# A change to a kernel

A Trainium2 kernel in raw Bass. Each change is traced through the code before it is run; then its result is given, and at the end why.

## The inputs

From the reference program:

~~~python
kernel_name = 'mk_adj_ffn_d1_adj_r2_1f863c'
_drawn_inputs = setup_inputs
def setup_inputs(seed: int=0):
    np.random.seed(seed)
    _w = jnp.asarray
    def _rec_inputs():
        import jax
        import jax.numpy as jnp
        _gk = jax.random.key(seed)
        x = -0.0002928 + 1 * jax.random.normal(jax.random.fold_in(_gk, 1), (32, 256, 256), jnp.float32)
        _a = jax.random.bernoulli(jax.random.fold_in(_gk, 2), 0.0625, (256, 256))
        adj = _a.astype(jnp.int32)
        return (x, adj)
    x, adj = _rec_inputs()
    def _L0_gnn_setup():
        import jax, jax.numpy as jnp
        import numpy as np
        D_MODEL = 256
        NUM_HEADS = 8
        D_HEAD = D_MODEL // NUM_HEADS
        B, N = (4, 1024)
        key = jax.random.key(seed)
        ks = jax.random.split(key, 10)
        s = 1.0 / np.sqrt(D_MODEL)
        inp = {'h': jax.random.normal(ks[0], (B, N, D_MODEL), dtype=jnp.float32), 'adj': jax.random.randint(ks[1], (N, N), 0, 2, dtype=jnp.int32), 'Wq': jax.random.uniform(ks[2], (D_MODEL, D_MODEL), jnp.float32, -s, s), 'bq': jax.random.uniform(ks[3], (D_MODEL,), jnp.float32, -s, s), 'Wk': jax.random.uniform(ks[4], (D_MODEL, D_MODEL), jnp.float32, -s, s), 'bk': jax.random.uniform(ks[5], (D_MODEL,), jnp.float32, -s, s), 'Wv': jax.random.uniform(ks[6], (D_MODEL, D_MODEL), jnp.float32, -s, s), 'bv': jax.random.uniform(ks[7], (D_MODEL,), jnp.float32, -s, s), 'Wo': jax.random.uniform(ks[8], (D_MODEL, D_MODEL), jnp.float32, -s, s), 'bo': jax.random.uniform(ks[9], (D_MODEL,), jnp.float32, -s, s)}
        return inp
    _L0_gnn_all = _L0_gnn_setup()
    _L0_gnn_in = {k: v for k, v in _L0_gnn_all.items() if k in ('Wq', 'bq', 'Wk', 'bk', 'Wv', 'bv', 'Wo', 'bo')}
    del _L0_gnn_all
    def _L0_ffn_setup():
        import jax, jax.numpy as jnp
        import numpy as np
        NEXPERTS = 16
        key = jax.random.key(seed)
        k1, k2, k3, k4 = jax.random.split(key, 4)
        B, S, D = (4, 1024, 256)
        E, Sets, F = (16, 4, 32)
        scale = 0.02
        return {'x': jax.random.normal(k1, (B, S, D), dtype=jnp.float32), 'controller': jax.random.normal(k2, (D, E, Sets), dtype=jnp.float32) * scale, 'f1': jax.random.normal(k3, (D, E, Sets, F), dtype=jnp.float32) * scale, 'f2': jax.random.normal(k4, (E, Sets, F, D), dtype=jnp.float32) * scale}
    _L0_ffn_all = _L0_ffn_setup()
    _L0_ffn_in = {k: v for k, v in _L0_ffn_all.items() if k in ('controller', 'f1', 'f2')}
    del _L0_ffn_all
    return {'x': x, 'adj': adj, 'L0_gnn_Wq': _L0_gnn_in['Wq'], 'L0_gnn_bq': _L0_gnn_in['bq'], 'L0_gnn_Wk': _L0_gnn_in['Wk'], 'L0_gnn_bk': _L0_gnn_in['bk'], 'L0_gnn_Wv': _L0_gnn_in['Wv'], 'L0_gnn_bv': _L0_gnn_in['bv'], 'L0_gnn_Wo': _L0_gnn_in['Wo'], 'L0_gnn_bo': _L0_gnn_in['bo'], 'L0_ffn_controller': _L0_ffn_in['controller'], 'L0_ffn_f1': _L0_ffn_in['f1'], 'L0_ffn_f2': _L0_ffn_in['f2']}
def setup_inputs(seed=0):
    import zlib
    import numpy as np
    out = dict(_drawn_inputs(seed))
    spreads = {}
    factors = {'L0_gnn_bq': 28.886, 'L0_gnn_bk': 64.0, 'L0_gnn_bv': 2.804}
    for name, (base, spread) in spreads.items():
        noise = np.random.default_rng([zlib.crc32(name.encode()), seed]).standard_normal(out[name].shape)
        drawn = base * np.exp(spread * noise) if base else spread * noise
        out[name] = jnp.asarray(drawn.astype(out[name].dtype))
    for name, factor in factors.items():
        out[name] = (out[name] * factor).astype(out[name].dtype)
    return out
~~~

## The kernel

This version passes the check below. Parts that the changes do not touch are left out, as marked.

~~~python
from contextlib import ExitStack
import numpy as np
# ... lines 3 to 8 stand in the diff
ACT = mybir.ActivationFunctionType
AX = mybir.AxisListType
P = 128
HEADS = 8
EPS = 1e-5
MASKED = -3.0e38
T = 16
def gnn_moe_kernel(nc, x, adj, Wq, bq, Wk, bk, Wv, bv, Wo, bo, controller, f1, f2, out):
    B, N, D = x.shape
    DH = D // HEADS
    KT = D // P
    QT = N // P
    G = HEADS * DH // P
    HPG = P // DH
    PAIRS = HEADS // 2
    SCALE = float(1.0 / np.sqrt(DH))
    TILES = B * N // P
    ES = controller.shape[1] * controller.shape[2]
    F = f1.shape[3]
    CT = 16
    CHUNKS = TILES // CT
    UT = 4
    UNITS = CT // UT
    GPT = P // T
    CG = CT * GPT
# ... lines 34 to 40 left out
    def by_expert(c, tile):
        first = c * CG + GPT * tile
        rows = slice(first, first + GPT) if isinstance(c, int) else bass.ds(first, GPT)
        return scratch[rows, :].rearrange("(c two) (e d) -> (two e) c d", two=2, d=D)
    xt = x.rearrange("b (t p) d -> p (b t) d", p=P)
    ot = out.rearrange("b (t p) d -> p (b t) d", p=P)
    with ExitStack() as ctx:
        def sb(name, shape, dt=F32):
            return ctx.enter_context(nc.sbuf_tensor(name, shape, dt))
        def sem(name):
            return ctx.enter_context(nc.semaphore(name))
        X1 = sb("X1", [P, TILES, D])
        f1s = sb("f1s", [P, KT, ES, F])
        f2s = sb("f2s", [P, QUADS, D])
        ctl = sb("ctl", [P, KT, 2, ES])
        tie = sb("tie", [P, 1, T])
        ident = sb("ident", [P, P])
# ... lines 58 to 113 stand in the diff
        Ob = bank[6]
        M = (bank[7], bank[3])
        w_in = sem("w_in")
        ffn_in = sem("ffn_in")
        x_in = [sem("x_in0"), sem("x_in1")]
        consts = sem("consts")
        zeroed = sem("zeroed")
        setup_dve = sem("setup_dve")
        wt_ready = sem("wt_ready")
        wt_saved = sem("wt_saved")
        dve_chain = sem("dve_chain")
        act_chain = sem("act_chain")
        ln_done = sem("ln_done")
        bo_added = sem("bo_added")
# ... lines 128 to 133 stand in the diff
        exp_done = sem("exp_done")
        pt_ready = sem("pt_ready")
        pt_dve = sem("pt_dve")
# ... lines 137 to 139 left out
        rbc_ready, rbc_saved = sem("rbc_ready"), sem("rbc_saved")
        onorm_done = sem("onorm_done")
        wo_ready = sem("wo_ready")
        res_done = sem("res_done")
# ... lines 144 to 161 left out
        def wait(eng, s, value):
            if isinstance(value, int) and value <= 0:
                return
            eng.wait_ge(s, value)
        def batches(eng, body):
            body(0, 0, False)
            body(1, 1, False)
            with eng.Fori(1, B // 2 - 1) as i:
                for par in range(2):
# ... lines 171 to 176 stand in the diff
            t, k = divmod(m, 2)
            tile = u * UT + t
            src = bank[4 + (8 * u + m) % 3][:, :].rearrange("p (g e) -> p g e", e=ES)
            return copy(XS[:, k, :, GPT * tile:GPT * tile + GPT].rearrange("p e g -> p g e"), src)
        def one_hot_block(half, j):
            r = slice(32 * j, 32 * j + 32)
            return (permBD[r, half, :, j, :],
                    bank[3][r, half * 2 * P:(half + 1) * 2 * P].rearrange("p (t e) -> p t e", t=2))
        def inner_block(q, j):
            r = slice(32 * j, 32 * j + 32)
# ... lines 187 to 204 stand in the diff
            sp.dma_start(f2s[:, :, :], f2.rearrange("e s f d -> (e s f) d").rearrange("(q p) d -> p q d", p=P))\
              .then_inc(ffn_in, 16)
            def move(c, q):
                n = c * QUADS + q
                wait(sp, st_dve, n + 1)
                wait(sp, st_act, n + 1)
                for j in range(4):
                    sp.dma_start(by_group(c, q, j), stage[32 * j:32 * j + 32, q % 2, :, :]).then_inc(moved[q % 2], 16)
            def gather(c, tile):
                if tile < 2:
                    for m in moved:
                        wait(sp, m, (c + 1) * (QUADS // 2) * 64)
                else:
                    wait(sp, sc_ready, c * (CT // 2) + tile // 2)
                sp.dma_start(XR[:, tile % 2, :, :], by_expert(c, tile)).then_inc(gathered[tile % 2], 16)
            def store(c, s):
                n = c * (CT // 2) + s
                wait(sp, fin_done, n + 1)
                tiles = slice(2 * n, 2 * n + 2) if isinstance(n, int) else bass.ds(n * 2, 2)
                sp.dma_start(ot[:, tiles, :], X1[:, tiles, :]).then_inc(out_done, 16)
            with sp.Fori(0, CHUNKS) as c:
                for q in range(QUADS):
                    move(c, q)
                for s in range(CT // 2):
# ... lines 229 to 232 left out
                store(c, CT // 2 - 1)
            sp.wait_ge(out_done, CHUNKS * (CT // 2) * 16)
        @block.gpsimd
        def _(pool):
            nc.gpsimd.memset(ident[:, :], 0.0).then_inc(consts, 1)
            nc.gpsimd.memset(identb[:, :], 0.0).then_inc(consts, 1)
            pool.wait_ge(consts, 2)
# ... lines 240 to 246 stand in the diff
            values = np.linspace(0.0, 1e-6, T).astype(np.float32)
            for t in range(T):
                nc.gpsimd.memset(tie[:, 0, t:t + 1], float(values[t])).then_inc(zeroed, 1)
# ... lines 250 to 256 stand in the diff
                n = c * UNITS + u
                wait(pool, perm_done, n + 1)
                wait(pool, sc_ready, (c - 1) * (CT // 2) + 2 * u + 2)
                nc.gpsimd.tensor_tensor(permT[:, u * UT * P:(u + 1) * UT * P], one[:, u % 2, :], one[:, u % 2, :],
                                        ALU.mult).then_inc(kept, 1)
            for u in range(UNITS):
                keep(0, u)
            with pool.Fori(1, CHUNKS) as c:
                for u in range(UNITS):
                    keep(c, u)
        @block.tensor
        def _(pe):
# ... lines 269 to 287 stand in the diff
                for g in range(G):
                    for k in range(KT):
                        last = nc.tensor.matmul(m[:, g * N:g * N + N], WT[:, w, k, g * P:g * P + P], hT[:, k, :],
                                                start=(k == 0), stop=(k == KT - 1))
# ... lines 292 to 321 stand in the diff
                    o = h - 2
                    bb, o = (b, o) if o >= 0 else (prev(b), o + 8)
                    if o % 4 == 3:
# ... lines 325 to 327 left out
                    for k in range(QT):
                        for t in range(QT):
                            last = nc.tensor.transpose(PTb[h % 2][:, k * N + t * P:k * N + t * P + P],
                                                       Ps[:, pr % 2, t, h % 2, k * P:k * P + P], ident[:, :])
                    last.then_inc(pt_ready, 1)
            def pv(b, par, g):
                wait(pe, pt_dve, b * 6 + 3 * g + 3)
                wait(pe, pt_act, b * 2 + g + 1)
                if g == 0:
                    wait(pe, onorm_done, b)
                    wait(pe, v_saved, b + 1)
                for k in range(QT):
                    for j in range(HPG):
                        h = g * HPG + j
                        last = nc.tensor.matmul(Ob[32 * j:32 * j + 32, g * N:g * N + N],
                                                Vs[:, par, k, h * DH:h * DH + DH], PTs[:, h, k * N:k * N + N],
                                                start=(k == 0), stop=(k == QT - 1))
                last.then_inc(pv_ready, 1)
# ... lines 346 to 352 stand in the diff
                                                   rexp[:, t, g * P:g * P + P], ident[:, :])
                last.then_inc(rbc_ready, 1)
            def o_project(b):
                wait(pe, onorm_done, b + 1)
                wait(pe, rbc_saved, b + 1)
                for t in range(QT):
                    for g in range(G):
                        last = nc.tensor.matmul(M[0][:, t * D:t * D + D], OT[:, g, t * P:t * P + P], WT[:, 3, g, :],
                                                start=(g == 0), stop=(g == G - 1))
                last.then_inc(wo_ready, 1)
# ... lines 363 to 390 stand in the diff
            pv(B - 1, 1, 1)
# ... lines 392 to 398 stand in the diff
                for k in range(KT):
                    for t in range(UT):
                        last = nc.tensor.transpose(bank[k][:, t * P:t * P + P],
                                                   h2[:, par, t, k * P:k * P + P], ident[:, :])
                last.then_inc(h2T_ready, 1)
            def logits(n):
                wait(pe, h2T_saved, n + 1)
                wait(pe, perm_done, n)
                for k in range(KT):
                    last = nc.tensor.matmul(bank[2][:, :], ctl[:, k, :, :], h2T[:, k, :],
                                            start=(k == 0), stop=(k == KT - 1))
# ... lines 410 to 418 left out
            def select(c, u, t):
# ... lines 420 to 423 left out
                for k in range(KT):
# ... lines 425 to 431 left out
                    nc.tensor.matmul(bank[4 + m % 3][:, :], h2[:, u % 2, t, k * P:k * P + P],
                                     permBD[:, half, t % 2, :, :], start=True, stop=True).then_inc(sel_ready, 1)
# ... lines 434 to 455 left out
            def scatter(c, s):
# ... lines 457 to 461 left out
                for tt in range(2):
                    wait(pe, gathered[tt], (n + 1) * 16)
                    for j in range(4):
                        pr = (2 * s + tt) * 4 + j
# ... lines 466 to 506 left out
            for s in range(CT // 2):
                scatter(CHUNKS - 1, s)
        @block.scalar
        def _(act):
            for t, b in ((bqs, bq), (bks, bk)):
                act.dma_start(t[:, :], b.rearrange("(g p) -> p g", p=P), allow_slow_non_contiguous=True).then_inc(w_in, 16)
            act.dma_start(bvb[:, :, :], bv.partition_broadcast(P).unsqueeze(1).broadcast_to([P, 2, D])).then_inc(w_in, 16)
            act.dma_start(bob[:, :, :], bo.partition_broadcast(P).unsqueeze(1).broadcast_to([P, 2, D])).then_inc(w_in, 16)
            act.wait_ge(w_in, 16 * 9)
# ... lines 516 to 541 stand in the diff
                else:
                    wait(act, pt_ready, b * 8 + 2 * (pr - 2) + 2)
                if pr == 0:
                    wait(act, rexp_done, b)
                for t in range(QT):
                    wait(act, max_done, b * 8 + 2 * pr + t + 1)
                    for h in range(2):
                        last = nc.scalar.activation(Ps[:, pr % 2, t, h, :], S[(2 * pr + t) % 3][:, h * N:h * N + N],
                                                    ACT.Exp, bias=nmax[:, pr % 2, t, h:h + 1],
                                                    accum_out=sums[:, 2 * pr + h, t:t + 1])
                    last.then_inc(exp_done, 1)
            def save_pt(b, h):
                wait(act, pt_ready, b * 8 + h + 1)
                wait(act, pv_ready, 2 * b + h // 4 - 1)
# ... lines 556 to 581 stand in the diff
            def save_h2T(n):
                wait(act, h2T_ready, n + 1)
                wait(act, perm_done, n)
                for k in range(KT):
                    last = nc.scalar.copy(h2T[:, k, :], bank[k][:, :])
                last.then_inc(h2T_saved, 1)
            def save_one_hot(n, half):
                wait(act, pbt_ready, n + 1)
                wait(act, sel_ready, n * 8 - 4 + 4 * half)
                for j in (0, 1):
                    last = nc.scalar.copy(*one_hot_block(half, j))
                last.then_inc(pbd_act, 1)
            def save_selected(c, u, m):
                wait(act, sel_ready, (c * UNITS + u) * 8 + m + 1)
                copy_selected(nc.scalar.copy, u, m).then_inc(sel_act, 1)
# ... lines 597 to 608 left out
            def experts(c):
                def save_inner(q):
                    wait(act, in_ready, c * QUADS + q + 1)
                    wait(act, f2_ready, (c * QUADS + q) * 2 - 2)
                    for j in (0, 1):
                        dst, src = inner_block(q, j)
                        last = nc.scalar.activation(dst, src, ACT.Relu)
                    last.then_inc(in_act, 1)
                save_inner(0)
                for q in range(QUADS):
                    if q + 1 < QUADS:
                        save_inner(q + 1)
# ... lines 621 to 627 stand in the diff
            for u in range(UNITS):
                unit(0, u, True)
            experts(0)
            with act.Fori(1, CHUNKS - 1) as c:
# ... lines 632 to 638 left out
        def _(dve):
            chain = [0, 0]
            def link(ins):
                chain[1] += 1
                ins.then_inc(dve_chain, 1)
                dve.wait_ge(dve_chain, chain[0] + chain[1])
            dve.wait_ge(w_in, 16 * 9)
            link(nc.vector.tensor_scalar(adjf, adjs, 0, None, ALU.not_equal))
            link(nc.vector.tensor_reduce(nanv[:, 0, :], adjf, AX.X, ALU.max))
            link(nc.vector.reciprocal(nanv[:, 1, :], nanv[:, 0, :]))
            link(nc.vector.tensor_tensor(nanv[:, 1, :], nanv[:, 1, :], nanv[:, 0, :], ALU.mult))
# ... lines 650 to 684 stand in the diff
                                                   root[:, 1, t:t + 1], ALU.subtract, ALU.mult)
                last.then_inc(ln_done, 1)
            def save_v(b, par):
# ... lines 688 to 700 stand in the diff
                nc.vector.tensor_copy(PTs[:, h, :], PTb[h % 2][:, :]).then_inc(pt_dve, 1)
            def reciprocals(b):
                wait(dve, exp_done, b * 8 + 8)
                link(nc.vector.reciprocal(rsum[:, :, :], sums[:, :, :]))
                for t in range(QT):
                    last = nc.vector.tensor_scalar(
                        rexp[:, t, :].rearrange("p (h d) -> p h d", h=HEADS),
                        rsum[:, :, t:t + 1].broadcast_to([P, HEADS, DH]), nanv[:, 1, t:t + 1], None, ALU.mult)
                last.then_inc(rexp_done, 1)
# ... lines 710 to 771 stand in the diff
                wait(dve, sel_ready, n * 8 - 8)
                for t in range(UT):
                    tile = n * UT + t
                    if isinstance(n, int):
                        mean, r = mv2[:, tile, 0:1], root[:, 1, tile:tile + 1]
                    else:
                        mean = mv2[:, bass.ds(tile, 1), 0:1].rearrange("p a b -> p (a b)")
                        r = root[:, 1, bass.ds(tile, 1)]
                    last = nc.vector.tensor_scalar(h2[:, par, t, :], xtile(tile), mean, r, ALU.subtract, ALU.mult)
                last.then_inc(h2_done, 1)
            def one_hot(n, par):
                wait(dve, log_ready, n + 1)
                link(nc.vector.tensor_tensor(LT.rearrange("p (g t) -> p g t", t=T),
                                             bank[2][:, :].rearrange("p (g t) -> p g t", t=T),
# ... lines 786 to 805 left out
            def finish(c, s):
                n = c * (CT // 2) + s
                wait(dve, sc_ready, n + 1)
                xb = X1[:, 2 * n:2 * n + 2, :] if isinstance(n, int) else X1[:, bass.ds(n * 2, 2), :]
# ... lines 810 to 830 left out
            def experts(c):
                def save_inner(q):
                    wait(dve, in_ready, c * QUADS + q + 1)
                    wait(dve, f2_ready, (c * QUADS + q) * 2 - 2)
                    for j in (2, 3):
                        dst, src = inner_block(q, j)
                        last = nc.vector.tensor_scalar(dst, src, 0.0, None, ALU.max)
                    last.then_inc(in_dve, 1)
                save_inner(0)
                for q in range(QUADS):
                    if q + 1 < QUADS:
                        save_inner(q + 1)
# ... lines 843 to 849 stand in the diff
            save_one_hot(0, 0)
            save_one_hot(0, 1)
# ... lines 852 to 854 left out
            with dve.Fori(1, CHUNKS - 1) as c:
# ... lines 856 to 861 left out
            for s in range(CT // 2):
# ... lines 863 to 866 left out
def kernel(**inputs):
# ... lines 868 to 875 left out
    shape = inputs['x'].shape
# ... lines 877 to 880 left out
~~~

## The check

Each version is built for the chip and then run in the instruction-level simulator with its race detector on. The run must end, and the outputs must be finite and agree with the reference within bounds. A version can fail by a data race, a semaphore race, a deadlock, NaN or inf, wrong values, a read of memory that it has not written, or a refusal by the build. The simulator fills memory that was never written with NaN and refuses most reads of bytes that still belong to an earlier tile.

## Change 1, to the kernel above

~~~diff
--- before.py
+++ after.py
@@ -3,6 +3,7 @@
 import concourse.bass as bass
 from concourse import mybir
 F32 = mybir.dt.float32
+F32R = mybir.dt.float32r
 BF16 = mybir.dt.bfloat16
 I32 = mybir.dt.int32
 ALU = mybir.AluOpType
@@ -58,56 +59,54 @@
         identb = sb("identb", [P, P], BF16)
         stats = sb("stats", [P, 2, 6])
         mv = sb("mv", [P, QT, 2])
+        newt = sb("newt", [P, 1])
         mvr = sb("mvr", [P, QT, 2])
         mv2 = sb("mv2", [P, TILES, 2])
         root = sb("root", [P, 4, TILES])
         gmax = sb("gmax", [P, UT * GPT])
-        region = sb("region", [P, KT * ES * CG])
-        at = [0]
-        def part(*shape):
-            n = int(np.prod(shape))
-            v = region[:, at[0]:at[0] + n]
-            at[0] += n
-            names = "abcd"[:len(shape)]
-            if len(shape) > 1:
-                v = v.rearrange(f"p ({' '.join(names)}) -> p {' '.join(names)}",
-                                **{k: s for k, s in zip(names, shape)})
+        bqs = sb("bqs", [P, G])
+        bks = sb("bks", [P, G])
+        nmax = sb("nmax", [P, 2, QT, 2])
+        sums = sb("sums", [P, HEADS, QT])
+        rsum = sb("rsum", [P, HEADS, QT])
+        nanv = sb("nanv", [P, 2, QT])
+        floor = (nc.sbuf_base + 31) // 32 * 32
+        at = [floor]
+        def place(name, shape, dt=F32):
+            v = nc.alloc_sbuf_tensor_at(name, shape, dt, offset=at[0])
+            at[0] += int(np.prod(shape[1:])) * (2 if dt == BF16 else 4)
             return v
-        KPad = part(2, G, HPG, N)
-        PTs = part(HEADS, QT * N)
-        Ps = part(2, QT, 2, N)
-        WT = part(4, KT, D)
-        QTs = part(2, G, N)
-        Vs = part(2, QT, D)
-        hT = part(KT, N)
-        rexp = part(QT, D)
-        rbc = part(G, N)
-        bqs = part(G)
-        bks = part(G)
-        nmax = part(2, QT, 2)
-        sums = part(HEADS, QT)
-        rsum = part(HEADS, QT)
-        nanv = part(2, QT)
-        assert at[0] <= KT * ES * CG
-        XS = region[:, :].rearrange("p (k e g) -> p k e g", k=KT, e=ES)
-        h2 = sb("work", [P, 2, UT, D])
-        hn = h2[:, 0, 0:QT, :]
-        OT = h2[:, 0, 2:2 + G, :]
-        wtmp = h2[:, 1, :, :]
-        wtmp2 = h2[:, 0, :, :]
-        h2T = sb("h2T", [P, KT, UT * P])
+        parts = place("parts", [P, 4, G, N], F32R)
+        stack = place("stack", [P, 2, HPG, 2, G * N], F32R)
+        PTs = place("PTs", [P, HEADS, QT * N])
+        Ps = place("Ps", [P, 2, QT, 2, N])
+        WT = place("WT", [P, 4, KT, D])
+        Vs = place("Vs", [P, 2, QT, D])
+        hT = place("hT", [P, KT, N])
+        rexp = place("rexp", [P, QT, D])
+        rbc = place("rbc", [P, G, N])
+        hn = place("hn", [P, QT, D])
+        OT = place("OT", [P, G, N])
+        bvb = place("bvb", [P, 2, D])
+        bob = place("bob", [P, 2, D])
+        maskb = place("maskb", [P, QT, 2, N], BF16)
+        attention_end = at[0]
+        wtmp = PTs[:, 0:4, :].rearrange("p h (a d) -> p (h a) d", a=2)
+        adjs = PTs[:, 4, :].bitcast(I32).rearrange("p (t k) -> p t k", t=QT)
+        adjf = PTs[:, 5, :].rearrange("p (t k) -> p t k", t=QT)
+        at[0] = floor
+        XS = place("XS", [P, KT, ES, CG])
+        h2 = place("h2", [P, 2, UT, D])
+        h2T = place("h2T", [P, KT, UT * P])
         LT = h2T[:, 0, :]
-        one = sb("one", [P, 2, UT * P])
-        permT = sb("permT", [P, CT * P])
-        permBD = sb("permBD", [P, 2, 2, 4, P])
-        innerBD = sb("innerBD", [P, 2, 4, 4, 32])
-        stage = sb("stage", [P, 2, 4, D])
+        permT = place("permT", [P, CT * P])
+        stage = place("stage", [P, 2, 4, D])
         XR = stage
-        bvb = stage[:, 0, 0:2, :]
-        bob = stage[:, 0, 2:4, :]
-        maskb = stage[:, 1, 0:2, :].bitcast(BF16).rearrange("p a (b k) -> p a b k", b=2)
-        adjs = permT[:, 0:QT * N].bitcast(I32).rearrange("p (t k) -> p t k", t=QT)
-        adjf = permT[:, 512:512 + QT * N].rearrange("p (t k) -> p t k", t=QT)
+        assert at[0] >= attention_end
+        one = place("one", [P, 2, UT * P])
+        permBD = place("permBD", [P, 2, 2, 4, P])
+        innerBD = place("innerBD", [P, 2, 4, 4, 32])
+        assert at[0] <= nc.sbuf_usable_end
         bank = [ctx.enter_context(nc.psum_tensor(f"bank{i}", [P, 512], F32)) for i in range(8)]
         S = bank[0:3]
         PTb = bank[4:6]
@@ -128,6 +127,8 @@
         hT_ready, hT_saved = sem("hT_ready"), sem("hT_saved")
         q_ready, q_saved = sem("q_ready"), sem("q_saved")
         k_ready, k_saved = sem("k_ready"), sem("k_saved")
+        q_high, k_high = sem("q_high"), sem("k_high")
+        stacked = [[sem("stacked00"), sem("stacked01")], [sem("stacked10"), sem("stacked11")]]
         v_ready, v_saved = sem("v_ready"), sem("v_saved")
         s_ready = sem("s_ready")
         max_done = sem("max_done")
@@ -171,6 +172,8 @@
                     body(i * 2 + par, par, False)
             body(B - 2, 0, False)
             body(B - 1, 1, True)
+        def xbatch(v, b):
+            return v[:, b * QT:b * QT + QT, :] if isinstance(b, int) else v[:, bass.ds(b * QT, QT), :]
         def prev(b):
             return b - 1
         def copy_selected(copy, u, m):
@@ -187,18 +190,31 @@
             return innerBD[r, q % 2, :, j, :], bank[q % 2][r, 0:CG].rearrange("p (g i) -> p g i", g=4)
         @block.sync
         def _(sp):
-            for k, W in enumerate((Wq, Wk)):
+            for k, W in enumerate((Wq, Wk, Wv, Wo)):
                 sp.dma_start(wtmp[:, 2 * k:2 * k + 2, :], W.rearrange("(t p) i -> p t i", p=P)).then_inc(w_in, 16)
-            for k, W in enumerate((Wv, Wo)):
-                sp.dma_start(wtmp2[:, 2 * k:2 * k + 2, :], W.rearrange("(t p) i -> p t i", p=P)).then_inc(w_in, 16)
             sp.dma_start(adjs, adj.rearrange("(t p) k -> p t k", p=P)).then_inc(w_in, 16)
-            sp.dma_start(X1[:, 0:QT, :], xt[:, 0:QT, :]).then_inc(x_in[0], 16)
-            sp.dma_start(X1[:, QT:2 * QT, :], xt[:, QT:2 * QT, :]).then_inc(x_in[1], 16)
-            with sp.Fori(1, B // 2) as i:
+            def load_x(b, par):
+                wait(sp, x_in[par], (b - par) * 8)
+                sp.dma_start(xbatch(X1, b), xbatch(xt, b)).then_inc(x_in[par], 16)
+            def stack_parts(b, par):
+                wait(sp, q_saved, b + 1)
+                wait(sp, k_saved, b + 1)
+                for j in range(HPG):
+                    src = parts[32 * j:32 * j + 32, :, :, :].rearrange("p s g n -> p s (g n)")
+                    for r, chosen in enumerate((slice(0, 3, 2), slice(0, 4, 3), slice(1, 3, 1), slice(1, 4, 2))):
+                        sp.dma_start(stack[32 * r:32 * r + 32, par, j, :, :].bitcast(F32), src[:, chosen, :].bitcast(F32))\
+                            .then_inc(stacked[par][j // 2], 16)
+            for b in range(4):
+                load_x(b, b % 2)
+            stack_parts(0, 0)
+            stack_parts(1, 1)
+            with sp.Fori(1, B // 2 - 1) as i:
                 for par in range(2):
-                    sp.wait_ge(x_in[par], i * 16)
-                    b = i * 2 + par
-                    sp.dma_start(X1[:, bass.ds(b * QT, QT), :], xt[:, bass.ds(b * QT, QT), :]).then_inc(x_in[par], 16)
+                    load_x(i * 2 + (2 + par), par)
+                for par in range(2):
+                    stack_parts(i * 2 + par, par)
+            stack_parts(B - 2, 0)
+            stack_parts(B - 1, 1)
             sp.dma_start(f1s[:, :, :, :], f1.rearrange("(t p) e s f -> p t (e s) f", p=P)).then_inc(ffn_in, 16)
             for half in range(2):
                 sp.dma_start(ctl[:, :, half, :], controller.rearrange("(t p) e s -> p t (e s)", p=P)).then_inc(ffn_in, 16)
@@ -240,7 +256,6 @@
             for m in (ident, identb):
                 nc.gpsimd.affine_select(out=m[:, :], in_=m[:, :], compare_op=ALU.not_equal, fill=1.0, base=0,
                                         pattern=[[-1, P]], channel_multiplier=1).then_inc(consts, 1)
-            nc.gpsimd.memset(KPad, 0.0).then_inc(zeroed, 1)
             nc.gpsimd.memset(permBD[:, :, :, :, :], 0.0).then_inc(zeroed, 1)
             nc.gpsimd.memset(innerBD[:, :, :, :, :], 0.0).then_inc(zeroed, 1)
             nc.gpsimd.memset(one[:, :, :], 0.0).then_inc(zeroed, 1)
@@ -250,7 +265,7 @@
             pool.wait_ge(w_in, 16 * 9)
             def add_bo(b, par, last):
                 wait(pool, ln_done, b + 1)
-                xb = X1[:, bass.ds(b * QT, QT), :] if not isinstance(b, int) else X1[:, b * QT:b * QT + QT, :]
+                xb = xbatch(X1, b)
                 nc.gpsimd.tensor_tensor(xb, xb, bob[:, :, :], ALU.add).then_inc(bo_added, 1)
             batches(pool, add_bo)
             def keep(c, u):
@@ -269,19 +284,21 @@
             pe.wait_ge(consts, 4)
             pe.wait_ge(w_in, 16 * 9)
             for k in range(4):
-                src = wtmp if k < 2 else wtmp2
                 for ob in range(KT):
                     for ib in range(KT):
                         last = nc.tensor.transpose(bank[k][:, ib * D + ob * P:ib * D + ob * P + P],
-                                                   src[:, 2 * (k % 2) + ob, ib * P:ib * P + P], ident[:, :])
+                                                   wtmp[:, 2 * k + ob, ib * P:ib * P + P], ident[:, :])
                 last.then_inc(wt_ready, 1)
             pe.wait_ge(wt_saved, 4)
             def h_transpose(b):
                 wait(pe, ln_done, b + 1)
-                wait(pe, v_saved, b)
+                if isinstance(b, int) and b < 3:
+                    wait(pe, hT_saved, b)
+                else:
+                    wait(pe, rbc_saved, b - 2)
                 for t in range(QT):
                     for k in range(KT):
-                        last = nc.tensor.transpose(M[1][:, k * N + t * P:k * N + t * P + P],
+                        last = nc.tensor.transpose(M[0][:, k * N + t * P:k * N + t * P + P],
                                                    hn[:, t, k * P:k * P + P], ident[:, :])
                 last.then_inc(hT_ready, 1)
             def project(w, m, ready):
@@ -292,30 +309,32 @@
                 last.then_inc(ready, 1)
             def q_project(b):
                 wait(pe, hT_saved, b + 1)
+                wait(pe, v_saved, b)
                 project(0, M[1], q_ready)
             def k_project(b):
-                wait(pe, res_done, b - 1)
-                project(1, M[0], k_ready)
+                wait(pe, q_saved, b + 1)
+                project(1, M[1], k_ready)
             def v_project(b):
-                wait(pe, q_saved, b + 1)
+                wait(pe, k_saved, b + 1)
                 for t in range(QT):
                     for k in range(KT):
                         last = nc.tensor.matmul(M[1][:, t * D:t * D + D], hT[:, k, t * P:t * P + P], WT[:, 2, k, :],
                                                 start=(k == 0), stop=(k == KT - 1))
                 last.then_inc(v_ready, 1)
             def scores(b, par, pr):
-                g, j = divmod(2 * pr, HPG)
-                if pr == 0:
-                    wait(pe, q_saved, b + 1)
-                    wait(pe, k_saved, b + 1)
+                if pr < 2:
+                    wait(pe, stacked[par][pr], 256 * (b // 2 + 1) if isinstance(b, int) else (b - par) * 128 + 256)
                 for t in range(QT):
                     n = 2 * pr + t
                     before = n - 3 if n > 2 else (-2, -1, -3)[n]
                     wait(pe, exp_done, b * 8 + before + 1)
                     s = S[n % 3]
                     nc.tensor.matmul(s[:, :], identb[:, :], maskb[:, t, :, :], start=True, stop=False)
-                    nc.tensor.matmul(s[:, :], QTs[:, par, g, t * P:t * P + P], KPad[:, par, g, j:j + 2, :],
-                                     start=False, stop=True).then_inc(s_ready, 1)
+                    for h in range(2):
+                        g, j = divmod(2 * pr + h, HPG)
+                        last = nc.tensor.matmul(s[:, h * N:h * N + N], stack[:, par, j, 0, g * N + t * P:g * N + t * P + P],
+                                                stack[:, par, j, 1, g * N:g * N + N], start=False, stop=True)
+                    last.then_inc(s_ready, 1)
             def p_transpose(b, par, pr):
                 wait(pe, exp_done, b * 8 + 2 * pr + 2)
                 for h in (2 * pr, 2 * pr + 1):
@@ -346,7 +365,7 @@
             def r_transpose(b, last):
                 wait(pe, rexp_done, b + 1)
                 if not last:
-                    wait(pe, k_saved, b + 2)
+                    wait(pe, hT_saved, b + 3)
                 for g in range(G):
                     for t in range(QT):
                         last = nc.tensor.transpose(M[0][:, g * N + t * P:g * N + t * P + P],
@@ -363,28 +382,32 @@
             h_transpose(0)
             q_project(0)
             k_project(0)
+            v_project(0)
+            h_transpose(1)
             def batch(b, par, last):
                 first = isinstance(b, int) and b == 0
+                late = isinstance(b, int) and b >= B - 2
                 scores(b, par, 0)
-                v_project(b)
+                if not last:
+                    q_project(b + 1)
                 if not first:
                     pv(prev(b), 1 - par, 1)
                 scores(b, par, 1)
                 if not first:
-                    r_transpose(prev(b), False)
+                    r_transpose(prev(b), last)
                 p_transpose(b, par, 0)
+                if not last:
+                    k_project(b + 1)
                 scores(b, par, 2)
-                if not last:
-                    h_transpose(b + 1)
+                if not first:
+                    o_project(prev(b))
                 p_transpose(b, par, 1)
-                if not first:
-                    o_project(prev(b))
                 scores(b, par, 3)
                 if not last:
-                    q_project(b + 1)
+                    v_project(b + 1)
+                if not late:
+                    h_transpose(b + 2)
                 p_transpose(b, par, 2)
-                if not last:
-                    k_project(b + 1)
                 pv(b, par, 0)
                 p_transpose(b, par, 3)
             batches(pe, batch)
@@ -392,7 +415,7 @@
             r_transpose(B - 1, True)
             o_project(B - 1)
             pe.wait_ge(ffn_in, 16 * 4)
-            pe.wait_ge(zeroed, 4 + T)
+            pe.wait_ge(zeroed, 3 + T)
             pe.wait_ge(res_done, B)
             def unit_transpose(n, par):
                 wait(pe, h2_done, n + 1)
@@ -516,26 +539,26 @@
             nc.scalar.mul(bqs[:, :], bqs[:, :], SCALE).then_inc(act_chain, 1)
             for k in range(4):
                 act.wait_ge(wt_ready, k + 1)
-                nc.scalar.copy(WT[:, k, :, :], bank[k][:, :]).then_inc(wt_saved, 1)
+                nc.scalar.mul(WT[:, k, :, :], bank[k][:, :], SCALE if k == 0 else 1.0).then_inc(wt_saved, 1)
             act.wait_ge(act_chain, 1)
-            act.wait_ge(zeroed, 1)
             def save_hT(b):
                 wait(act, hT_ready, b + 1)
-                nc.scalar.copy(hT, M[1][:, :]).then_inc(hT_saved, 1)
+                nc.scalar.copy(hT[:, :, :], M[0][:, :]).then_inc(hT_saved, 1)
+            def save_high(b, par, which, ready, bias, done):
+                wait(act, ready, b + 1)
+                if which == 0:
+                    for h in range(2):
+                        wait(act, stacked[1 - par][h], stacked_before(b, par))
+                for g in range(G):
+                    last = nc.scalar.activation(parts[:, 2 * which, g, :], M[1][:, g * N:g * N + N], ACT.Identity,
+                                                bias=bias[:, g:g + 1])
+                last.then_inc(done, 1)
+            def stacked_before(b, par):
+                return 256 * ((b + 1) // 2) if isinstance(b, int) else (b + par) * 128
             def save_q(b, par):
-                wait(act, q_ready, b + 1)
-                for g in range(G):
-                    last = nc.scalar.activation(QTs[:, par, g, :], M[1][:, g * N:g * N + N], ACT.Identity,
-                                                bias=bqs[:, g:g + 1], scale=SCALE)
-                last.then_inc(q_saved, 1)
+                save_high(b, par, 0, q_ready, bqs, q_high)
             def save_k(b, par):
-                wait(act, k_ready, b + 1)
-                for g in range(G):
-                    for j in range(HPG):
-                        r = slice(32 * j, 32 * j + 32)
-                        last = nc.scalar.activation(KPad[r, par, g, j, :], M[0][r, g * N:g * N + N], ACT.Identity,
-                                                    bias=bks[r, g:g + 1])
-                last.then_inc(k_saved, 1)
+                save_high(b, par, 1, k_ready, bks, k_high)
             def exps(b, pr):
                 if pr < 2:
                     wait(act, pt_ready, b * 8 + 4 * (pr // 2) + 2 * pr - 2)
@@ -556,26 +579,29 @@
                 nc.scalar.copy(PTs[:, h, :], PTb[h % 2][:, :]).then_inc(pt_act, 1)
             def save_rbc(b):
                 wait(act, rbc_ready, b + 1)
-                nc.scalar.copy(rbc, M[0][:, :]).then_inc(rbc_saved, 1)
+                nc.scalar.copy(rbc[:, :, :], M[0][:, :]).then_inc(rbc_saved, 1)
             save_hT(0)
             save_q(0, 0)
             save_k(0, 0)
+            save_hT(1)
             def batch(b, par, last):
                 first = isinstance(b, int) and b == 0
                 if not first:
                     save_pt(prev(b), 7)
+                late = isinstance(b, int) and b >= B - 2
                 exps(b, 0)
+                if not last:
+                    save_q(b + 1, 1 - par)
                 exps(b, 1)
                 if not first:
                     save_rbc(prev(b))
+                if not last:
+                    save_k(b + 1, 1 - par)
                 exps(b, 2)
-                if not last:
-                    save_hT(b + 1)
                 save_pt(b, 3)
                 exps(b, 3)
-                if not last:
-                    save_q(b + 1, 1 - par)
-                    save_k(b + 1, 1 - par)
+                if not late:
+                    save_hT(b + 2)
             batches(act, batch)
             save_pt(B - 1, 7)
             save_rbc(B - 1)
@@ -621,7 +647,7 @@
                     wait(act, f2_ready, (c * QUADS + q) * 2 + 2)
                     wait(act, moved[q % 2], (c * (QUADS // 2) + q // 2) * 64)
                     nc.scalar.copy(stage[:, q % 2, 2:4, :], bank[5 + 2 * (q % 2)][:, :]).then_inc(st_act, 1)
-            act.wait_ge(zeroed, 4 + T)
+            act.wait_ge(zeroed, 3 + T)
             save_h2T(0)
             save_one_hot(0, 0)
             save_one_hot(0, 1)
@@ -650,35 +676,46 @@
             for h in range(2):
                 last = nc.vector.tensor_scalar(maskb[:, :, h, :], adjf, 0.0, MASKED, ALU.is_equal, ALU.mult)
             last.then_inc(setup_dve, 1)
-            dve.wait_ge(wt_ready, 4)
-            def statistics(tile, dst):
-                nc.vector.memset(root[:, 3, 0:1], 0.0)
-                for t in range(QT):
-                    last = nc.vector.bn_stats(stats[:, t, :], tile(t))
-                link(last)
-                nc.vector.memset(root[:, 3, 0:1], 0.0)
-                for t in range(QT):
-                    last = nc.vector.bn_aggr(dst(t), stats[:, t, :])
-                return last
+            def mark(ins):
+                chain[1] += 1
+                ins.then_inc(dve_chain, 1)
+            def chain_wait():
+                dve.wait_ge(dve_chain, chain[0] + chain[1])
+            def root_step(i, n, variance):
+                X, Y, A, C = (root[:, j, 0:n] for j in range(4))
+                if i == 0:
+                    return nc.vector.tensor_scalar(X, variance, EPS, None, ALU.add)
+                if i == 1:
+                    return nc.vector.tensor_scalar(Y.bitcast(I32), X.bitcast(I32), -0.5, float(0x5f3759df),
+                                                   ALU.mult, ALU.add)
+                if i % 3 == 2:
+                    return nc.vector.scalar_tensor_tensor(A, Y, -0.5, Y, ALU.mult, ALU.mult)
+                if i % 3 == 0:
+                    return nc.vector.tensor_tensor(C, A, X, ALU.mult)
+                return nc.vector.scalar_tensor_tensor(Y, C, 1.5, Y, ALU.add, ALU.mult)
+            ROOT_STEPS = 11
             def inverse_root(n, variance):
-                X, Y, A, C = (root[:, i, 0:n] for i in range(4))
-                link(nc.vector.tensor_scalar(X, variance, EPS, None, ALU.add))
-                link(nc.vector.tensor_scalar(Y.bitcast(I32), X.bitcast(I32), -0.5, float(0x5f3759df),
-                                             ALU.mult, ALU.add))
-                for _ in range(3):
-                    link(nc.vector.scalar_tensor_tensor(A, Y, -0.5, Y, ALU.mult, ALU.mult))
-                    link(nc.vector.tensor_tensor(C, A, X, ALU.mult))
-                    link(nc.vector.scalar_tensor_tensor(Y, C, 1.5, Y, ALU.add, ALU.mult))
-            ROOT_LINKS = 11
+                for i in range(ROOT_STEPS):
+                    link(root_step(i, n, variance))
             def xtile(i):
                 return X1[:, i, :] if isinstance(i, int) else X1[:, bass.ds(i, 1), :].rearrange("p o d -> p (o d)")
-            def xbatch(b):
-                return X1[:, b * QT:b * QT + QT, :] if isinstance(b, int) else X1[:, bass.ds(b * QT, QT), :]
-            def layer_norm(b, par):
+            def sums_of(b, par):
                 wait(dve, x_in[par], (b // 2) * 16 + 16 if isinstance(b, int) else (b - par) * 8 + 16)
-                link(statistics(lambda t: xtile(b * QT + t), lambda t: mv[:, t, :]))
-                inverse_root(QT, mv[:, :, 1])
+                nc.vector.memset(newt[:, :], 0.0)
+                for t in range(QT):
+                    last = nc.vector.bn_stats(stats[:, t, :], xtile(b * QT + t))
+                mark(last)
+            def mean_variance(dst):
+                chain_wait()
+                nc.vector.memset(newt[:, :], 0.0)
+                for t in range(QT):
+                    last = nc.vector.bn_aggr(dst[:, t, :], stats[:, t, :])
+                mark(last)
+            def step(i):
+                chain_wait()
+                mark(root_step(i, QT, mv[:, :, 1]))
             def apply_norm(b):
+                chain_wait()
                 wait(dve, hT_ready, b)
                 for t in range(QT):
                     last = nc.vector.tensor_scalar(hn[:, t, :], xtile(b * QT + t), mv[:, t, 0:1],
@@ -688,13 +725,27 @@
                 wait(dve, v_ready, b + 1)
                 nc.vector.tensor_tensor(Vs[:, par, :, :], M[1][:, :].rearrange("p (t d) -> p t d", t=QT), bvb[:, :, :],
                                         ALU.add).then_inc(v_saved, 1)
-            def maxima(b, pr):
-                for t in range(QT):
-                    n = 2 * pr + t
-                    wait(dve, s_ready, b * 8 + n + 1)
-                    wait(dve, exp_done, b * 8 + n - 3)
-                    nc.vector.tensor_reduce(nmax[:, pr % 2, t, :], S[n % 3][:, :].rearrange("p (h k) -> p h k", h=2),
-                                            AX.X, ALU.max, negate=True).then_inc(max_done, 1)
+            def save_low(b, which, high, bias, done, between):
+                wait(dve, high, b + 1)
+                for g in range(G):
+                    last = nc.vector.scalar_tensor_tensor(parts[:, 2 * which + 1, g, :], M[1][:, g * N:g * N + N],
+                                                          bias[:, g:g + 1], parts[:, 2 * which, g, :].bitcast(F32),
+                                                          ALU.add, ALU.subtract)
+                    if g == 0:
+                        between()
+                last.then_inc(done, 1)
+            def nothing():
+                pass
+            def save_q(b, between=nothing):
+                save_low(b, 0, q_high, bqs, q_saved, between)
+            def save_k(b, between=nothing):
+                save_low(b, 1, k_high, bks, k_saved, between)
+            def maximum(b, pr, t):
+                n = 2 * pr + t
+                wait(dve, s_ready, b * 8 + n + 1)
+                wait(dve, exp_done, b * 8 + n - 3)
+                nc.vector.tensor_reduce(nmax[:, pr % 2, t, :], S[n % 3][:, :].rearrange("p (h k) -> p h k", h=2),
+                                        AX.X, ALU.max, negate=True).then_inc(max_done, 1)
             def save_pt(b, h):
                 wait(dve, pt_ready, b * 8 + h + 1)
                 wait(dve, pv_ready, 2 * b + h // 4 - 1)
@@ -710,62 +761,106 @@
             def normalise(b):
                 wait(dve, rbc_saved, b + 1)
                 wait(dve, pv_ready, 2 * b + 2)
-                nc.vector.tensor_tensor(OT, Ob[:, :].rearrange("p (g q) -> p g q", g=G), rbc, ALU.mult)\
+                nc.vector.tensor_tensor(OT[:, :, :], Ob[:, :].rearrange("p (g q) -> p g q", g=G), rbc[:, :, :],
+                                        ALU.mult)\
                     .then_inc(onorm_done, 1)
             def residual(b):
                 wait(dve, wo_ready, b + 1)
                 wait(dve, bo_added, b + 1)
-                xb = xbatch(b)
+                xb = xbatch(X1, b)
                 nc.vector.tensor_tensor(xb, xb, M[0][:, :].rearrange("p (t d) -> p t d", t=QT), ALU.add)\
                     .then_inc(res_done, 1)
+            def sums_of_result(b):
                 wait(dve, res_done, b + 1)
-                link(statistics(lambda t: xtile(b * QT + t), lambda t: mvr[:, t, :]))
+                nc.vector.memset(newt[:, :], 0.0)
+                for t in range(QT):
+                    last = nc.vector.bn_stats(stats[:, t, :], xtile(b * QT + t))
+                mark(last)
+            def keep_statistics(b):
+                chain_wait()
                 tiles = slice(b * QT, b * QT + QT) if isinstance(b, int) else bass.ds(b * QT, QT)
                 nc.vector.tensor_copy(mv2[:, tiles, :], mvr[:, :, :])
-            layer_norm(0, 0)
-            apply_norm(0)
-            layer_norm(1, 1)
-            apply_norm(1)
+            for b in range(2):
+                sums_of(b, b % 2)
+                mean_variance(mv)
+                for i in range(ROOT_STEPS):
+                    step(i)
+                apply_norm(b)
+                if b == 0:
+                    save_q(0)
+                    save_k(0)
+                    save_v(0, 0)
             before = chain[1]
-            FRONT = 2 + ROOT_LINKS
+            FRONT = 2 + ROOT_STEPS
             BACK = 3
-            LINKS = FRONT + BACK
+            MARKS = FRONT + BACK
             def batch(b, par, last):
                 first = isinstance(b, int) and b == 0
                 late = isinstance(b, int) and b >= B - 2
-                chain[0], chain[1] = (before if first else b * LINKS + (before - BACK)), 0
+                def norm_step(i):
+                    if not late:
+                        step(i)
+                chain[0], chain[1] = (before if first else b * MARKS + (before - BACK)), 0
                 if last:
                     chain[0] -= FRONT
                 if not first:
                     save_pt(prev(b), 6)
                     reciprocals(prev(b))
-                maxima(b, 0)
-                save_v(b, par)
-                maxima(b, 1)
+                if not late:
+                    sums_of(b + 2, par)
+                maximum(b, 0, 0)
+                if not late:
+                    mean_variance(mv)
+                maximum(b, 0, 1)
+                norm_step(0)
+                if not last:
+                    save_q(b + 1, lambda: norm_step(1))
+                norm_step(2)
+                maximum(b, 1, 0)
+                norm_step(3)
+                maximum(b, 1, 1)
+                norm_step(4)
+                save_pt(b, 0)
+                norm_step(5)
+                save_pt(b, 1)
+                norm_step(6)
                 if not first:
                     normalise(prev(b))
-                save_pt(b, 0)
-                save_pt(b, 1)
-                maxima(b, 2)
+                norm_step(7)
+                if not last:
+                    save_k(b + 1, lambda: norm_step(8))
+                norm_step(9)
+                maximum(b, 2, 0)
+                norm_step(10)
+                maximum(b, 2, 1)
                 save_pt(b, 2)
-                if not first:
-                    residual(prev(b))
-                maxima(b, 3)
-                if not late:
-                    layer_norm(b + 2, par)
-                save_pt(b, 4)
-                save_pt(b, 5)
                 if not late:
                     apply_norm(b + 2)
+                if not first:
+                    residual(prev(b))
+                maximum(b, 3, 0)
+                if not first:
+                    sums_of_result(prev(b))
+                maximum(b, 3, 1)
+                if not first:
+                    mean_variance(mvr)
+                if not last:
+                    save_v(b + 1, 1 - par)
+                save_pt(b, 4)
+                if not first:
+                    keep_statistics(prev(b))
+                save_pt(b, 5)
             batches(dve, batch)
             chain[0], chain[1] = chain[0] + chain[1], 0
             save_pt(B - 1, 6)
             reciprocals(B - 1)
             normalise(B - 1)
             residual(B - 1)
-            nc.vector.memset(rsum[:, :, :], 0.0).then_inc(dve_chain, 1)
-            chain[1] += 1
-            dve.wait_ge(dve_chain, chain[0] + chain[1])
+            sums_of_result(B - 1)
+            mean_variance(mvr)
+            keep_statistics(B - 1)
+            mark(nc.vector.memset(rsum[:, :, :], 0.0))
+            chain_wait()
             inverse_root(TILES, mv2[:, :, 1])
             base = chain[0] + chain[1]
             def norm_unit(n, par):
@@ -843,7 +938,7 @@
                     wait(dve, f2_ready, (c * QUADS + q) * 2 + 1)
                     wait(dve, moved[q % 2], (c * (QUADS // 2) + q // 2) * 64)
                     nc.vector.tensor_copy(stage[:, q % 2, 0:2, :], bank[4 + 2 * (q % 2)][:, :]).then_inc(st_dve, 1)
-            dve.wait_ge(zeroed, 4 + T)
+            dve.wait_ge(zeroed, 3 + T)
             chain[0], chain[1] = base, 0
             norm_unit(0, 0)
             one_hot(0, 0)
~~~

### Trace

1. The diff, in order.
- New `F32R` dtype name.
- SBUF layout: `newt` and six small tensors become separate. `region` gives way to `place(...)`, two overlays starting at `floor`; `parts` and `stack` are new, `wtmp`, `adjs`, `adjf` move into `PTs`. `one`, `permBD`, `innerBD` sit above both overlays.
- Semaphores `q_high`, `k_high` and `stacked[par][h]`.
- SP: weights and adj into `wtmp` and `adjs`; `load_x`; `stack_parts`.
- Pool: `KPad` memset removed, so `zeroed` totals 3 + T; `xbatch` helper.
- PE: h transposes go to `M[0]`, q, k and v projections to `M[1]`; scores read `stack`; batch order is rearranged.
- ACT: `WT[0]` scaled by SCALE, `save_high` writes `parts`, new batch order.
- DVE: `save_low`, layer-norm steps interleaved with other work, statistics split, and marks counted as 13 + 3.

2. Sizes. x is (32, 256, 256): B=32, N=256, D=256, DH=32, HPG=128/32=4, G=2, QT=2, TILES=64, CG=128.
Attention overlay per partition: 8192 + 32768 + 16384 + 8192 + 8192 + 4096 + eight of 2048 (hT, rexp, rbc, hn, OT, bvb, bob, maskb) = 94208.
FFN overlay: 65536 + 8192 + 4096 + 8192 + 8192 = 94208. `assert at[0] >= attention_end` holds with equality.
Above it: 4096 + 8192 + 4096 = 16384.

3. Does the whole fit? Named tensors: X1 65536, f1s 16384, f2s 16384 (QUADS is 2048/128=16 by the rearrange), ctl 1024, tie 64, ident 512, identb 256, stats 48, mv 16, newt 4, mvr 16, mv2 512, root 1024, gmax 128, the six small ones 192: 102100. With each padded to 32 bytes, 102240. Sum 102240 + 94208 + 16384 = 212832. The Trainium skill's SBUF page gives about 208 KiB usable, 212992 bytes. That is tight, but no printed line exceeds the limit.

4. Do the setup aliases hold? `w_in` receives four weights, adj and four ACT loads: nine, matching `16 * 9`. `wtmp` is `PTs[:, 0:4]`, 4 x 2 = 8 rows of 256, as `2 * k + ob` up to 7 needs. The first `PTs` write, `save_pt(0, 0)`, waits `pt_ready`, which PE raises after its weight transposes. `adjf` is overwritten by DVE's own `save_pt(0, 5)`, behind `dve_chain` waits that cover the mask ops. The dropped `dve.wait_ge(wt_ready, 4)` guarded `hn` over `wtmp2`; `hn` now has its own bytes. `zeroed` counts 3 + 16, and all three waits changed to `3 + T`. These close.

5. Operands of the new scores. `parts` order s: q high, q low, k high, k low. The slices choose (0,2), (0,3), (1,2), (1,3), so the four 32-row blocks sum all products of high and low. The mask matmul has `start=True`, covers 512 columns, and the two head matmuls add into 256 each. `save_low` has only one PSUM tensor input. The `bitcast(F32)` DMAs copy same-width data. The Trainium skill does not say whether a builder wants the float32r producer marked beyond this.

6. How much does `stacked` receive per batch? The SP lines are `for j in range(HPG)`, four slices for r, and `.then_inc(stacked[par][j // 2], 16)`. With HPG=4:
- j=0: four DMAs on index 0, 64.
- j=1: four on index 0, total 128.
- j=2 and j=3: eight on index 1, total 128.
So one call adds 128 to each of `stacked[par][0]` and `stacked[par][1]`; 256 is the sum over both. The same kernel's `moved` counts 4 DMAs as 64, which agrees with 16 per DMA, and the Trainium skill's DMA page says a completion increments by 16.

7. What do the waits want? PE in `scores` has `wait(pe, stacked[par][pr], 256 * (b // 2 + 1) ...)`. For b=0, pr=0 that is `stacked[0][0] >= 256`. After `stack_parts(0, 0)` it holds 128. For b=1 the wait is again 256 on `stacked[1][0]`, with 128 supplied. A middle batch, i=1 par=0, b=2: `(b - par) * 128 + 256` = 512, while two calls supply 256. For b=31: 256 * 16 = 4096, against 16 * 128 = 2048. Every batch asks for twice the supply.

8. Could a later batch supply the missing 128 at b=0? The next writer of `stacked[0][0]` is `stack_parts(2, 0)`. It begins with `wait(sp, q_saved, b + 1)`, thus `q_saved >= 3`. Before it SP must also pass `stack_parts(1, 1)`, wanting `q_saved >= 2` and `k_saved >= 2`.
`q_saved` reaches 1 from the prologue `save_q(0)`. Its second increment is DVE's `save_q(b + 1, ...)` in batch 0, which waits `q_high >= 2`. ACT raises that in `save_q(1, 1)` inside batch 0, after `exps(0, 0)`.

9. Does ACT get there? `exps(0, 0)` waits `max_done >= 1`. DVE's `maximum(0, 0, 0)` waits `s_ready >= 1`. PE raises `s_ready` only in `scores(0, 0, 0)`, after the 256 wait. PE's program before this point has just the prologue transposes and projections, and `q_project(1)` comes after `scores(0, 0, 0)`. Thus PE waits for SP, SP for DVE, DVE for ACT or PE, and ACT for PE through DVE. ACT's own guard in `save_high` for batch 1 is also too high: `stacked_before(1, 1)` = 256 * ((1 + 1) // 2) = 256 on `stacked[0][h]`, holding 128.

10. Does everything before that point run, so that this is what is met first? Prologue: `h_transpose(0)` waits `ln_done >= 1` and `hT_saved >= 0`. `q_project(0)` needs `hT_saved >= 1`; ACT's `save_high(0, 0)` waits `stacked[1][h] >= 256 * (1 // 2)` = 0, skipped. DVE's `save_q(0)` gives `q_saved` 1, then `k_project(0)`, `save_k(0)`, `v_project(0)` and `save_v(0, 0)` follow. `h_transpose(1)` waits `hT_saved >= 1` and `ln_done >= 2`; DVE's `apply_norm(1)` waits `hT_ready >= 1`, met. SP's `load_x(2, 0)` waits `x_in[0] >= 16`, met. The prologue ends, and PE meets the 256.

11. Remaining places in brief. Marks per regular batch: `sums_of` 1, `mean_variance` 1, eleven steps, `sums_of_result` 1, `mean_variance(mvr)` 1 give 15. `residual` adds no mark and `keep_statistics` adds none; `reciprocals` has one `link`, giving 16 = FRONT 13 + BACK 3. This balances.

12. Forecast. The tight space sum and the float32r operands are possible build matters, but no printed line breaks them. The `stacked` thresholds are certain on every schedule: 256 is demanded of a semaphore that can only hold 128 until the waiter moves. The run should stall at batch 0's first scores with SP, ACT, DVE and PE stuck.

Verdict before the run: it deadlocks (chance of passing: 4 in 100).

### Result

The version deadlocked.

~~~text
DeadlockException: Deadlock detected!
simulate(): machine quiescent with 37 timeline(s) still parked — deadlock:
  core 0 I-104: parked on SemWait { wait: SyncWait { sync_type: semaphore, id: 116, ant_name: Some("q_saved"), wait_mode: sem_ge_imm, wait_value: Some(2), wait_reg: None }, receive_overhead_ns: 0 }
  core 0 I-1067: parked on SemWait { wait: SyncWait { sync_type: semaphore, id: 121, ant_name: Some("stacked00"), wait_mode: sem_ge_imm, wait_value: Some(256), wait_reg: None }, receive_overhead_ns: 29 }
  core 0 I-3755: parked on SemWait { wait: SyncWait { sync_type: semaphore, id: 128, ant_name: Some("max_done"), wait_mode: sem_ge_imm, wait_value: Some(1), wait_reg: None }, receive_overhead_ns: 8 }
[cut]
~~~

## Trying a fix

Steps 6 to 9 found it: the `stacked00` park at 256 holds 128, leaving `q_saved` 2 and `max_done` 1 unmet; the message is cut there. Both threshold lines need halving. Separately, `h_transpose` overwrites `M[0]` without awaiting `residual`; `rbc_saved` precedes that read, so `res_done` must replace it.

~~~diff
--- before.py
+++ after.py
@@ -296,5 +296,5 @@
                     wait(pe, hT_saved, b)
                 else:
-                    wait(pe, rbc_saved, b - 2)
+                    wait(pe, res_done, b - 2)
                 for t in range(QT):
                     for k in range(KT):
@@ -324,5 +324,5 @@
             def scores(b, par, pr):
                 if pr < 2:
-                    wait(pe, stacked[par][pr], 256 * (b // 2 + 1) if isinstance(b, int) else (b - par) * 128 + 256)
+                    wait(pe, stacked[par][pr], 128 * (b // 2 + 1) if isinstance(b, int) else (b - par) * 64 + 128)
                 for t in range(QT):
                     n = 2 * pr + t
@@ -555,5 +555,5 @@
                 last.then_inc(done, 1)
             def stacked_before(b, par):
-                return 256 * ((b + 1) // 2) if isinstance(b, int) else (b + par) * 128
+                return 128 * ((b + 1) // 2) if isinstance(b, int) else (b + par) * 64
             def save_q(b, par):
                 save_high(b, par, 0, q_ready, bqs, q_high)
~~~

Each `stack_parts` call supplies 128 per semaphore, and both consumers now ask for exactly that, in fixed and looped batches. The `res_done` wait adds no cycle: `residual(b - 1)` needs the earlier `o_project(b - 1)` and `ln_done`, while `h_transpose(b + 2)` comes later on PE. The remaining risk is numerical error from the float32r split, or a conflict in left-out lines; a pass is likelier than not. Chance of passing: 82 in 100.

The patched version stopped with an error in the simulator.

~~~text
RuntimeError: I-1069: start=False matmul into bank0 outside an open accumulation group in that PSUM bank (none started, already stopped, or the data belongs to another group): missing start=True?
~~~

### A second try, on top of the first

The run gets past the 256 threshold, so the deadlock is gone and a fault that it hid shows. The message refuses a `start=False` matmul into bank0, which is `S[0]`, used by `scores`. There the mask matmul opens one group over all 512 columns with `start=True, stop=False`. Change 1 then replaced the single closing matmul by two of 256 columns, both `start=False, stop=True`: head 0 already closes the group, so head 1 accumulates outside an open one. The message does not name the head. A repair must give each head an open group with one stop. Masking each head's 256 columns separately does so, with equal output regions throughout, as `project` already does for g; moving only the stop would leave the regions unequal.

~~~diff
--- before.py
+++ after.py
@@ -330,7 +330,7 @@
                     wait(pe, exp_done, b * 8 + before + 1)
                     s = S[n % 3]
-                    nc.tensor.matmul(s[:, :], identb[:, :], maskb[:, t, :, :], start=True, stop=False)
                     for h in range(2):
                         g, j = divmod(2 * pr + h, HPG)
+                        nc.tensor.matmul(s[:, h * N:h * N + N], identb[:, :], maskb[:, t, h, :], start=True, stop=False)
                         last = nc.tensor.matmul(s[:, h * N:h * N + N], stack[:, par, j, 0, g * N + t * P:g * N + t * P + P],
                                                 stack[:, par, j, 1, g * N:g * N + N], start=False, stop=True)
~~~

Each head now opens, accumulates and closes its own group. Head 1's start clears the bank's written-bits but not head 0's finished sums, which receive no further addition, and `s_ready` still follows the last matmul. Semaphore counts and space are unchanged. What remains is whether float32r operands may join a group opened with BF16, and whether the split keeps the outputs within bounds. Chance of passing: 77 in 100.

The patched version passed the check.

The run confirms that the halved thresholds cure the deadlock and that space, float32r operands and values pass the check (not run on a chip). No run tested the `res_done` hunk alone. Two words were too strong: "must replace it", since a wait beside the old one would do, and "must give each head". The second patch removes both the early stop and the unequal regions, and the message names no head. The patch gives up the single 512-column mask matmul.

## Why change 1 failed

Three rules matter here. The first decides the deadlock; the other two concern faults that lay behind it.

A threshold must not exceed what its own semaphore can receive before the waiter moves. Before the change `scores` waited for `q_saved` and `k_saved`, one increment per batch each, so no DMA count entered. The rule comes from the code's increments and the Trainium skill's DMA page. A chip would hang too, since no engine can supply the count.

In this kernel the simulator lets a `start=False` matmul add only inside an open group. Before the change one matmul per score tile followed the mask and carried the only stop. The Trainium skill's PSUM page says that the last flag has no observable effect on hardware, so a chip would add both heads all the same, and the second patch serves only the check.

A bank may be rewritten only after its last reader. Before the change `k_project` was the next writer of `M[0]`, and it waited for `res_done`.

The trace in hindsight. The forecast was right. Step 6 decided it by counting 128 per semaphore instead of 256 per pair; steps 7 to 9 followed the wait to the circle, and step 9 also named the doubled ACT guard. The trace missed two things. Step 5 let both head matmuls add into the mask's group without noting that each has `stop=True`; the simulator refused one of these matmuls once the stall was gone. And `h_transpose` for b of 3 and more waits on `rbc_saved`, which does not protect the `o_project` result in `M[0]` from being overwritten before `residual` reads it; that was mended in the first try, so no run showed it. The pass of the patched version settles step 3's doubt about space and step 5's about float32r operands, as far as the build and the simulator go, and bears out the count in step 11.

To carry over. When a semaphore is split into several by an index such as `j // 2`, recount the increments that each one receives per call, and compare them with every wait on it, in all engines and in both the integer and the loop-variable formula. When one matmul becomes several, recheck which of them opens and closes the accumulation group.
